# A change to a kernel

A Trainium2 kernel in raw Bass. Each change is traced through the code before it is run; then its result is given, and at the end why.

## The kernel

This version passes the check below. Parts that the changes do not touch are left out, as marked.

~~~python
from contextlib import ExitStack
import concourse.bass as bass
import numpy as np
from concourse import mybir
P = 128
F32 = mybir.dt.float32
U32 = mybir.dt.uint32
I32 = mybir.dt.int32
ALU = mybir.AluOpType
ACT = mybir.ActivationFunctionType
AX = mybir.AxisListType.X
EPS = 1e-5
class Signal:
    def __init__(self, sem, per, unit=1):
        self.sem, self.per, self.unit = sem, per, unit
    def at(self, b, k=None):
        k = self.per - 1 if k is None else k
        return (b * self.per + (k + 1)) * self.unit
def wait(eng, sig, b, k=None):
    if isinstance(b, int) and b < 0:
        return
    eng.wait_ge(sig.sem, sig.at(b, k))
def decoder_layer(nc, x, ctx_in, w_qkv, w_out, wq, bq, wk, bk, wv, bv, wo, bo, router_w, w1, b1, w2, b2, out):
    B, S, D = x.shape
    K2 = ctx_in.shape[1]
    E, _, F = w1.shape
    H = 16
    DH = D // H
    SEG = 128
    NSEG = S // SEG
    KEYS = SEG // 2
    KC = D // P
    FC = F // P
    HH = H // KC
    NT = B * S // P
    TPB = S // P
    NTILE = NT + E - 1
    SCALE = float(DH) ** -0.5
    CH = -(-HH * K2 // P)
    LASTROWS = HH * K2 - (CH - 1) * P
    G0 = [min(c * P // (2 * K2), HH // 2 - 2) for c in range(CH)]
    assert (KC, NSEG, TPB, HH, DH, SEG // 2 * HH) == (2, 2, 2, 8, 16, 512) and 4 * K2 <= 512
    for g in range(HH // 2):
        lo, hi = 2 * g * K2 // P, (2 * (g + 1) * K2 - 1) // P
        assert hi == lo + 1 and all(0 <= g - G0[c] <= 1 for c in (lo, hi))
    with ExitStack() as top:
        def alloc(stack, name, shape, dt=F32):
            return stack.enter_context(nc.sbuf_tensor(name, shape, dt))
        def psum(name, shape):
            return top.enter_context(nc.psum_tensor(name, shape, F32))
        def signal(name, per, unit=1):
            return Signal(top.enter_context(nc.semaphore(name)), per, unit)
        ps_s = psum("ps_s", [P, 2, 512])
        ps_t = psum("ps_t", [P, 2, 512])
        ps_m = psum("ps_m", [P, 2, 512])
        ps_or = psum("ps_or", [P, 2, 512])
        ps_o, ps_r = ps_or[:, 0, :], ps_or[:, 1, :]
        w1s = alloc(top, "w1s", [P, E, KC, F])
        w2s = alloc(top, "w2s", [P, E, FC, D])
        logits = alloc(top, "logits", [P, NT, E])
        ident = alloc(top, "ident", [P, P])
        ones = alloc(top, "ones", [P, P])
        b1t = alloc(top, "b1t", [P, E * FC])
        eps = alloc(top, "eps", [P, 1])
        neg_half = alloc(top, "neg_half", [P, 1])
        with ExitStack() as part1:
            def sb1(name, shape, dt=F32):
                return alloc(part1, name, shape, dt)
            wqkv_s = sb1("wqkv_s", [P, KC, 3 * D])
            wout_s = sb1("wout_s", [P, KC, D])
            wT = sb1("wT", [P, 4, KC, D])
            router_s = sb1("router_s", [P, KC, E])
            bq_s = sb1("bq_s", [P, KC])
            bk_s = sb1("bk_s", [P, KC])
            bv_s = sb1("bv_s", [P, KC])
            bo_s = sb1("bo_s", [P, D])
            kmask = sb1("kmask", [P, HH])
            vmask = sb1("vmask", [P, CH, 64])
            xs = sb1("xs", [P, TPB, D])
            xres = sb1("xres", [P, TPB, D])
            xT = sb1("xT", [P, KC, S])
            xkT = sb1("xkT", [P, KC, NSEG, 2, KEYS])
            qT = sb1("qT", [P, KC, S])
            kT = sb1("kT", [P, KC, NSEG, KEYS])
            kblk = sb1("kblk", [P, KC, NSEG, HH, KEYS])
            vA = sb1("vA", [P, NSEG, D])
            prob = sb1("prob", [P, 2, 1024])
            probT = sb1("probT", [P, 2, 1024])
            mx = sb1("mx", [P, 2, H])
            den = sb1("den", [P, 2, H])
            rden = sb1("rden", [P, 2, H])
            rden_s = sb1("rden_s", [P, 2, H, DH])
            r_s = sb1("r_s", [P, 2 * P])
# ... lines 94 to 104 left out
            x1r = sb1("x1r", [P, TPB, D])
            x1T = sb1("x1T", [P, KC, S])
            qxT = sb1("qxT", [P, KC, S])
            ctx_s = sb1("ctx_s", [P, D])
# ... lines 109 to 112 left out
            x2s = sb1("x2s", [P, TPB, D])
            x2T = sb1("x2T", [P, KC, S])
        w_raw = [prob, probT]
        NG = NT * E
        XR = 4
        with ExitStack() as part2:
            def sb2(name, shape, dt=F32):
                return alloc(part2, name, shape, dt)
# ... lines 121 to 166 left out
        x2_dram = nc.dram_tensor("x2_rows", (B * S, D), F32, kind="Internal").ap()
# ... lines 168 to 179 left out
        UN = {"a": 2, "x": 4}
# ... lines 181 to 193 left out
        JN = {"xT": 2, "q": 2, "k": 1, "v": 2, "oa": 2, "x1T": 2, "ctxT": 1, "kx": 1, "qx": 2, "vx": 3, "ox": 2,
              "x2T": 2, "rt": 2}
        computed = {j: signal(f"computed_{j}", n) for j, n in JN.items()}
        taken = {j: signal(f"taken_{j}", n) for j, n in JN.items()}
# ... lines 198 to 208 left out
            part1_signals += group.values()
        pool2 = signal("pool2", 1)
        dve2 = signal("dve2", 1)
        exp2_done = signal("exp2_done", 1)
        counts_done = signal("counts_done", 1)
        hot_done = signal("hot_done", 1)
        entry_done = signal("entry_done", 1)
        hot_used = signal("hot_used", 1)
        table_done = signal("table_done", 1)
        table_ready = signal("table_ready", 1)
        f_names = ("idx_g_made", "idx_s_made", "xgT_done", "xgT_copied", "h_done", "h_copied", "hT_done", "gelu_done", "y_done",
                   "bias_added", "res_done", "st3_done", "mv3_done", "ve3_done", "rs3_done", "ln3_done")
        f = {n: signal(n, 1) for n in f_names}
        gathered = [signal(f"gathered{m}", 1, 16) for m in range(XR)]
        b2_loaded = [signal(f"b2_loaded{m}", 1, 16) for m in range(XR)]
        stored = [signal(f"stored{m}", 1, 16) for m in range(XR)]
        def wait_ring(eng, ring, g, m, behind=0):
            wait(eng, ring[(m - behind) % XR], g + (m - behind) // XR)
        def exists(b):
            return not isinstance(b, int) or 0 <= b < B
        JOBS = [
            [("ctxT", 0, 2), ("ox", 0, 3), ("kx", 0, 2), ("x1T", 1, 2)],
            [("qx", 0, 2), ("qx", 1, 2)],
            [("ox", 1, 3), ("vx", 0, 2), ("vx", 1, 2), ("vx", 2, 2)],
            [("oa", 0, 1), ("x2T", 0, 3), ("xT", 0, 0), ("xT", 1, 0), ("rt", 0, 3)],
            [("oa", 1, 1), ("q", 0, 0), ("q", 1, 0), ("k", 0, 0)],
            [("x2T", 1, 3), ("v", 0, 0), ("v", 1, 0), ("x1T", 0, 1), ("rt", 1, 3)],
        ]
        FLAT = [j for step in JOBS for j in step]
        assert len(FLAT) % 2 == 0
        UNITS = [("a", 0), ("a", 1), ("x", 0), ("x", 1), ("x", 2), ("x", 3)]
        LAG = {"a": 1, "x": 2}
        LAST_LAG = 3
        FIRST_FULL = LAST_LAG + 1
        def job_before(n, i):
            for back in range(2, 4 * len(FLAT), 2):
                m, it = (n - back) % len(FLAT), i + (n - back) // len(FLAT)
                if exists(it - FLAT[m][2]):
                    return FLAT[m][0], FLAT[m][1], it - FLAT[m][2]
            return None
        def unit_at(n, i):
            it = i + n // 6
            kind, k = UNITS[n % 6]
            return kind, k, it - LAG[kind], (n % 6) % 2
        def unit_before(n, i, by):
            for back in range(by, 24, by):
                u = unit_at(n - back, i)
                if exists(u[2]):
                    return u[:3]
            return None
        def wait_for(eng, signals, event):
            if event is not None:
                wait(eng, signals[event[0]], event[2], event[1])
        def bank_of(n):
            return ps_m[:, n % 2, 0:256]
        def jobs_of(step, i):
            start = sum(len(s) for s in JOBS[:step])
            for n, (job, k, lag) in enumerate(JOBS[step], start):
                if exists(i - lag):
                    yield n, job, k, i - lag
        block = top.enter_context(nc.Block())
        DVE_LEXP, DVE_ONEHOT, POOL2 = 3, 7, 4
        out_rows = out.rearrange("b s d -> (b s) d")
        def tail_of_part1(eng):
            for sig in part1_signals:
                wait(eng, sig, B - 1)
        N_LOADS = 12
        def for_tiles(eng, one, extra):
            first, last = 2 * XR, (NTILE - 2) // XR * XR
            for j in range(first):
                one(j, j // XR, j % XR)
            with eng.Fori(first // XR, last // XR) as g:
                for m in range(XR):
                    one(g * XR + m, g, m)
            for j in range(last, NTILE + extra):
                one(j, j // XR, j % XR)
        def loop_batches(eng, iteration):
            for i in range(FIRST_FULL):
                iteration(eng, i)
            with eng.Fori(FIRST_FULL, B) as i:
                iteration(eng, i)
            for i in range(B, B + LAST_LAG):
                iteration(eng, i)
        def settled(eng):
            eng.sem_inc(carried.sem, 1)
        def sp_iteration(sp, i):
            p, a, c, z = i, i - 1, i - 2, i - 3
            if exists(a):
                wait(sp, taken["oa"], a - 1, 1)
                sp.dma_start(xres[:], x_tiles(a)).then_inc(xres_loaded.sem, 16)
                wait(sp, computed["ctxT"], a - 1)
                sp.dma_start(ctx_s[0:K2, :], row_of(ctx_in, a)).then_inc(ctx_loaded.sem, 16)
            if exists(z):
                wait(sp, ln_done[2], z, 0)
                sp.dma_start(x2_tile(z, 0), x2s[:, 0, :]).then_inc(x2_stored[0].sem, 16)
                wait(sp, ln_done[2], z, 1)
                sp.dma_start(x2_tile(z, 1), x2s[:, 1, :]).then_inc(x2_stored[1].sem, 16)
            if not isinstance(i, int) or i < B - 1:
                wait(sp, computed["xT"], p)
                sp.dma_start(xs[:], x_tiles(p + 1)).then_inc(x_loaded.sem, 16)
        def row_of(t, b):
            if isinstance(b, int):
                return t[b]
            return t[bass.ds(b, 1)].rearrange("a s d -> (a s) d")
        def x_tiles(b):
            return row_of(x, b).rearrange("(t p) d -> p t d", p=P)
        def x2_tile(b, t):
            v = x2_dram.rearrange("(b t p) d -> b t p d", t=TPB, p=P)
            if isinstance(b, int):
                return v[b, t]
            return v[bass.ds(b, 1), t].rearrange("a p d -> (a p) d")
        def load_experts(sp, e):
            if isinstance(e, int):
                d1, d2, s1, s2 = w1s[:, e], w2s[:, e], w1[e], w2[e]
            else:
                d1 = w1s[:, bass.ds(e, 1)].rearrange("p a c f -> p (a c) f")
                d2 = w2s[:, bass.ds(e, 1)].rearrange("p a c f -> p (a c) f")
                s1 = w1[bass.ds(e, 1)].rearrange("a d f -> (a d) f")
                s2 = w2[bass.ds(e, 1)].rearrange("a d f -> (a d) f")
            sp.dma_start(d1, s1.rearrange("(c p) f -> p c f", p=P)).then_inc(experts_loaded.sem, 16)
            sp.dma_start(d2, s2.rearrange("(c p) d -> p c d", p=P)).then_inc(experts_loaded.sem, 16)
        @block.sync
        def _(sp):
            def load(dst, src):
                sp.dma_start(dst, src).then_inc(w_loaded.sem, 16)
            sp.dma_start(xs[:], x_tiles(0)).then_inc(x_loaded.sem, 16)
            load(wqkv_s[:], w_qkv.rearrange("(c p) n -> p c n", p=P))
            for n, w in enumerate((wq, wk, wv, wo)):
                raw = w_raw[n // 2][:, n % 2, 0:KC * D].rearrange("p (c d) -> p c d", c=KC)
                load(raw, w.rearrange("(c p) d -> p c d", p=P))
            load(wout_s[:], w_out.rearrange("(c p) n -> p c n", p=P))
            load(router_s[:], router_w.rearrange("(c p) n -> p c n", p=P))
            for dst, src in ((bq_s, bq), (bk_s, bk), (bv_s, bv)):
                with nc.allow_non_contiguous_dma("a bias of 256 values, by partition"):
                    load(dst[:], src.rearrange("(c p) -> p c", p=P))
            load(bo_s[:], bo.rearrange("(a d) -> a d", a=1).to_broadcast([P, D]))
            load(oTa[0:E * FC, 0, 0:P], b1.rearrange("e (c p) -> (e c) p", p=P))
            early = E - (B - 1 - FIRST_FULL)
            for i in range(FIRST_FULL):
                sp_iteration(sp, i)
                if i < early:
                    load_experts(sp, i)
            with sp.Fori(FIRST_FULL, B - 1) as i:
                sp_iteration(sp, i)
                load_experts(sp, i - (FIRST_FULL - early))
            for i in range(B - 1, B + LAST_LAG):
                sp_iteration(sp, i)
            sp.wait_ge(table_ready.sem, 2)
            def b2_load(j, g, m):
                e = sp.value_load(e_i[0:1, j:j + 1] if isinstance(j, int) else e_i[0:1, bass.ds(j, 1)],
                                  min_val=0, max_val=E - 1)
                wait(sp, f["bias_added"], j - XR)
                src = b2[bass.ds(e, 1), :].to_broadcast([P, D])
                sp.dma_start(b2r[:, m, :], src).then_inc(b2_loaded[m].sem, 16)
            for_tiles(sp, b2_load, 0)
        def transpose(dst, src):
            return nc.tensor.transpose(dst, src, ident[:])
        def pe_scores(pe, n, i):
            kind, k, b, par = unit_at(n, i)
            if not exists(b):
                return
            wait_for(pe, sub_done, unit_before(n, i, 1))
            if kind == "a":
                wait(pe, taken["q"], b)
                wait(pe, kblk_made, b)
                for h in range(KC):
                    last = nc.tensor.matmul(ps_s[:, h, :], qT[:, h, k * SEG:(k + 1) * SEG],
                                            kblk[:, h, k].rearrange("p h k -> p (h k)"), start=True, stop=True)
            else:
                wait(pe, taken["qx"], b)
                wait(pe, kxblk_made, b)
                t, h = k // 2, k % 2
                for q in range(2):
                    last = nc.tensor.matmul(ps_s[:, q, 0:4 * K2], qxT[:, h, t * P:(t + 1) * P],
                                            kxblk[:, h, 4 * q:4 * q + 4].rearrange("p h k -> p (h k)"),
                                            start=True, stop=True)
            last.then_inc(sc_done[kind].sem, 1)
        def pe_probT(pe, n, i):
            kind, k, b, par = unit_at(n, i)
            if not exists(b):
                return
            wait(pe, exp_done[kind], b, k)
            wait_for(pe, pT_copied, unit_before(n, i, 1))
            width = H * KEYS if kind == "a" else HH * K2
            for c in range(-(-width // P)):
                cols = min(P, width - c * P)
                last = transpose(ps_t[0:cols, c // 4, (c % 4) * P:(c % 4) * P + P],
                                 prob[:, par, c * P:c * P + cols])
            last.then_inc(pT_done[kind].sem, 1)
        def pe_attend(pe, n, i):
            kind, k, b, par = unit_at(n, i)
            if not exists(b):
                return
            wait_for(pe, norm_done, unit_before(n, i, 1))
            wait(pe, spread_done[kind], b, k)
            for h in range(KC if kind == "a" else 1):
                last = transpose(ps_r[:, h * P:(h + 1) * P],
                                 rden_s[:, par, h * HH:(h + 1) * HH].rearrange("p h d -> p (h d)"))
            last.then_inc(r_done[kind].sem, 1)
            wait(pe, pT_copied[kind], b, k)
            if kind == "a":
                wait(pe, taken["v"], b)
                for pair in range(H // 2):
                    g, h = pair % 4, pair // 4
                    last = nc.tensor.matmul(ps_o[32 * g:32 * g + 32, h * P:(h + 1) * P],
                                            vA[:, k, 32 * pair:32 * pair + 32],
                                            probT[:, par, pair * P:(pair + 1) * P], start=True, stop=True)
            else:
                wait(pe, taken["vx"], b)
                h = k % 2
                for part in range(2):
                    for g in range(HH // 2):
                        c = 2 * g * K2 // P + part
                        rows = LASTROWS if c == CH - 1 else P
                        off = 32 * (g - G0[c])
                        last = nc.tensor.matmul(ps_o[32 * g:32 * g + 32, 0:P], vX[0:rows, c, h, off:off + 32],
                                                probT[0:rows, par, c * P:(c + 1) * P],
                                                start=(part == 0), stop=(part == 1))
            last.then_inc(pv_done[kind].sem, 1)
        def pe_job(pe, n, job, k, b, i):
            dst = bank_of(n)
            wait_for(pe, taken, job_before(n, i))
            def project(lhs, rhs, dst=dst, width=D):
                for c in range(KC):
                    last = nc.tensor.matmul(dst[:, 0:width], lhs(c), rhs(c), start=(c == 0), stop=(c == KC - 1))
                return last
            cols = slice(k * P, (k + 1) * P)
            if job == "xT":
                wait(pe, x_loaded, b)
                for c in range(KC):
                    last = transpose(dst[:, c * P:(c + 1) * P], xs[:, k, c * P:(c + 1) * P])
            elif job == "x1T":
                wait(pe, ln_done[1], b, k)
                for c in range(KC):
                    last = transpose(dst[:, c * P:(c + 1) * P], x1[:, k, c * P:(c + 1) * P])
            elif job == "x2T":
                wait(pe, ln_done[2], b, k)
                for c in range(KC):
                    last = transpose(dst[:, c * P:(c + 1) * P], x2s[:, k, c * P:(c + 1) * P])
            elif job == "ctxT":
                wait(pe, ctx_loaded, b)
                for c in range(KC):
                    last = nc.tensor.transpose(dst[:, c * P:c * P + K2], ctx_s[0:K2, c * P:(c + 1) * P],
                                               ident[0:K2, 0:K2])
            elif job == "q":
                wait(pe, taken["xT"], b)
                last = project(lambda c: wqkv_s[:, c, cols], lambda c: xT[:, c, :])
            elif job == "k":
                for h in range(KC):
                    last = project(lambda c: wqkv_s[:, c, D + h * P:D + (h + 1) * P],
                                   lambda c: xkT[:, c, :, 0, :], dst[:, h * P:], P)
            elif job == "v":
                wait(pe, taken["xT"], b)
                last = project(lambda c: xkT[:, c, k].rearrange("p w k -> p (w k)"),
                               lambda c: wqkv_s[:, c, 2 * D:3 * D])
            elif job == "oa":
                wait(pe, norm_done["a"], b, k)
                last = project(lambda c: oTa[:, c, cols], lambda c: wout_s[:, c, :])
            elif job == "qx":
                wait(pe, taken["x1T"], b)
                last = project(lambda c: wT[:, 0, c, cols], lambda c: x1T[:, c, :])
            elif job == "kx":
                wait(pe, taken["ctxT"], b)
                for h in range(KC):
                    last = project(lambda c: wT[:, 1, c, h * P:(h + 1) * P],
                                   lambda c: ctxT3[:, c].rearrange("p r k -> p (r k)")[:, 0:P], dst[:, h * P:], P)
            elif job == "vx":
                wait(pe, taken["ctxT"], b)
                for m, ch in enumerate(range(2 * k, min(2 * k + 2, CH))):
                    off = ch * P % K2
                    last = project(
                        lambda c: ctxT3[:, c].rearrange("p r k -> p (r k)")[:, off:off + P],
                        lambda c: wT[:, 2, c].rearrange("p (h j) -> p h j", h=KC)[:, :, 32 * G0[ch]:32 * G0[ch] + 64],
                        dst[:, m * P:], P)
            elif job == "ox":
                wait(pe, norm_done["x"], b, 2 * k + 1)
                last = project(lambda c: oTx[:, c, cols], lambda c: wT[:, 3, c, :])
            elif job == "rt":
                wait(pe, taken["x2T"], b, k)
                last = project(lambda c: x2T[:, c, cols], lambda c: router_s[:, c, :], dst, E)
            last.then_inc(computed[job].sem, 1)
        def pe_iteration(pe, i):
            for s in range(6):
                pe_scores(pe, s, i)
                pe_probT(pe, s - 1, i)
                pe_attend(pe, s - 2, i)
                for n, job, k, b in jobs_of(s, i):
                    pe_job(pe, n, job, k, b, i)
        @block.tensor
        def _(pe):
            pe.wait_ge(w_loaded.sem, 16 * N_LOADS)
            pe.wait_ge(consts_ready.sem, 1)
            for n in range(4):
                raw = w_raw[n // 2][:, n % 2, 0:KC * D].rearrange("p (c d) -> p c d", c=KC)
                ps = (ps_s, ps_t)[n // 2][:, n % 2, :]
                for c in range(KC):
                    for r in range(KC):
                        last = transpose(ps[:, c * D + r * P:c * D + (r + 1) * P], raw[:, r, c * P:(c + 1) * P])
            nc.tensor.transpose(ps_o[:, 0:E * FC], oTa[0:E * FC, 0, 0:P],
                                ident[0:E * FC, 0:E * FC]).then_inc(wT_ready.sem, 1)
            pe.wait_ge(wT_drained.sem, 1)
            for c in range(KC):
                last = nc.tensor.matmul(ps_m[:, 0, 0:D], bv_s[:, c:c + 1].to_broadcast([P, P]), wT[:, 3, c, :],
                                        start=(c == 0), stop=(c == KC - 1))
            last.then_inc(wT_ready.sem, 1)
            pe.wait_ge(bo_ready.sem, 1)
            loop_batches(pe, pe_iteration)
            pe.wait_ge(pool2.sem, POOL2)
            pe.wait_ge(dve2.sem, DVE_ONEHOT)
            hot = onehot[:].rearrange("p t e -> p (t e)")
            nc.tensor.matmul(ps_s[:, 0, 0:NG], tri[:], hot, start=True, stop=True)
            nc.tensor.matmul(ps_s[:, 1, 0:NG], ones[:], hot, start=True, stop=True).then_inc(counts_done.sem, 1)
            pe.wait_ge(entry_done.sem, 1)
            for t in range(NT):
# ... lines 523 to 528 left out
            def gathered_rows(j, g, m):
                wait_ring(pe, gathered, g, m)
                wait(pe, f["xgT_copied"], j - 2)
                for c in range(KC):
                    last = transpose(ps_or[:, m % 2, c * P:(c + 1) * P], xg[:, m, c * P:(c + 1) * P])
                last.then_inc(f["xgT_done"].sem, 1)
            def expert_of(j):
                return pe.value_load(e_i[0:1, j:j + 1] if isinstance(j, int) else e_i[0:1, bass.ds(j, 1)],
                                     min_val=0, max_val=E - 1)
            def one(j, g, m):
                if not isinstance(j, int) or 1 <= j <= NTILE:
                    wait(pe, f["h_copied"], j - 1)
                    wait(pe, f["gelu_done"], j - 3)
# ... lines 542 to 544 left out
                    last.then_inc(f["hT_done"].sem, 1)
                if not isinstance(j, int) or j < NTILE:
                    e = expert_of(j)
                    wait(pe, f["xgT_copied"], j)
# ... lines 549 to 553 left out
                    last.then_inc(f["h_done"].sem, 1)
                if not isinstance(j, int) or j + 1 < NTILE:
                    gathered_rows(j + 1, g + (m + 1) // XR, (m + 1) % XR)
                if not isinstance(j, int) or 1 <= j <= NTILE:
# ... lines 558 to 566 left out
            for_tiles(pe, one, 1)
        def act_probT(act, n, i):
            kind, k, b, par = unit_at(n, i)
            if not exists(b):
                return
            wait(act, pT_done[kind], b, k)
            wait_for(act, pv_done, unit_before(n, i, 2))
            if kind == "a":
                last = nc.scalar.copy(probT[:, par, :], ps_t[:].rearrange("p b n -> p (b n)"))
            else:
                nc.scalar.copy(probT[:, par, 0:512], ps_t[:, 0, :])
                last = nc.scalar.copy(probT[0:LASTROWS, par, 512:640], ps_t[0:LASTROWS, 1, 0:P])
            last.then_inc(pT_copied[kind].sem, 1)
        def act_spread(act, n, i):
            kind, k, b, par = unit_at(n, i)
            if not exists(b):
                return
            heads = H if kind == "a" else HH
            wait(act, rec_done[kind], b, k)
            wait_for(act, r_done, unit_before(n, i, 2))
            nc.scalar.copy(rden_s[:, par, 0:heads],
                           rden[:, par, 0:heads, None].to_broadcast([P, heads, DH])).then_inc(
                               spread_done[kind].sem, 1)
        def act_rden(act, n, i):
            kind, k, b, par = unit_at(n, i)
            if not exists(b):
                return
            wait(act, r_done[kind], b, k)
            wait_for(act, norm_done, unit_before(n, i, 1))
            width = KC * P if kind == "a" else P
            nc.scalar.copy(r_s[:, 0:width], ps_r[:, 0:width]).then_inc(r_copied[kind].sem, 1)
        def act_exp(act, n, i):
            kind, k, b, par = unit_at(n, i)
            if not exists(b):
                return
            width = H * KEYS if kind == "a" else HH * K2
            wait(act, sub_done[kind], b, k)
            nc.scalar.activation(prob[:, par, 0:width], prob[:, par, 0:width], ACT.Exp,
                                 scale=SCALE).then_inc(exp_done[kind].sem, 1)
        def act_take(act, n, job, k, b):
            src = bank_of(n)
            wait(act, computed[job], b, k)
            pair = src.rearrange("p (c n) -> p c n", c=KC)
            cols = slice(k * P, (k + 1) * P)
            if job == "xT":
                wait(act, computed["q"], b - 1)
                wait(act, computed["v"], b - 1)
                nc.scalar.copy(xT[:, :, cols], pair)
                grid = pair.rearrange("p c (r o k e) -> p c r o k e", o=2, k=8, e=2)
                dst = xkT[:, :, k].rearrange("p c w (r o k) -> p c w r o k", o=2, k=8)
                for o in range(2):
                    for c in range(KC):
                        keys = grid[:, c, None, :, o, :, o].to_broadcast([P, 2, SEG // 32, 8])
                        last = nc.scalar.copy(dst[:, c, :, :, o, :], keys)
            elif job == "q":
                wait(act, sc_done["a"], b - 1)
                last = nc.scalar.copy(qT[:, k, :], src)
            elif job == "k":
                wait(act, kblk_made, b - 1)
                last = nc.scalar.copy(kT[:].rearrange("p c s k -> p (c s k)"), src)
            elif job == "v":
                wait(act, pv_done["a"], b - 1)
                dst = vA[:, k, :].rearrange("p (g o d) -> p g o d", o=2, d=DH)
                s4 = src.rearrange("p (g o d) -> p g o d", o=2, d=DH)
                for o in range(2):
                    rows = slice(o * KEYS, (o + 1) * KEYS)
                    last = nc.scalar.copy(dst[rows, :, o, :], s4[rows, :, o, :])
            elif job == "x1T":
                wait(act, computed["qx"], b - 1)
                last = nc.scalar.copy(x1T[:, :, cols], pair)
            elif job == "ctxT":
                wait(act, computed["kx"], b - 1)
                wait(act, computed["vx"], b - 1)
                for c in range(KC):
                    last = nc.scalar.copy(ctxT3[:, c], pair[:, c, None, 0:K2].to_broadcast([P, 3, K2]))
            elif job == "kx":
                wait(act, kxblk_made, b - 1)
                for c in range(KC):
                    last = nc.scalar.activation(kxT[:, c, :], pair[:, c, 0:K2], ACT.Identity, bias=bk_s[:, c:c + 1])
            elif job == "qx":
                wait(act, sc_done["x"], b - 1)
                last = nc.scalar.activation(qxT[:, k, :], src, ACT.Identity, bias=bq_s[:, k:k + 1])
            elif job == "x2T":
                wait(act, computed["rt"], b - 1, k)
                last = nc.scalar.copy(x2T[:, :, cols], pair)
            elif job == "rt":
                t = b * TPB + k
                dst = logits[:, t, :] if isinstance(t, int) else logits[:, bass.ds(t, 1), :].rearrange("p a e -> p (a e)")
                last = nc.scalar.copy(dst, src[:, 0:E])
            last.then_inc(taken[job].sem, 1)
        BY_DVE = ("oa", "ox", "vx")
        def act_iteration(act, i):
            for s in range(6):
                act_probT(act, s - 1, i)
                act_rden(act, s - 2, i)
                act_spread(act, s - 1, i)
                mine = [j for j in jobs_of(s, i) if j[1] not in BY_DVE]
                for j in mine[:1]:
                    act_take(act, *j)
                act_exp(act, s, i)
                for j in mine[1:]:
                    act_take(act, *j)
        @block.scalar
        def _(act):
            act.wait_ge(wT_ready.sem, 1)
            for n in range(4):
                ps = (ps_s, ps_t)[n // 2][:, n % 2, :]
                nc.scalar.copy(wT[:, n].rearrange("p c d -> p (c d)"), ps)
            nc.scalar.copy(b1t[:], ps_o[:, 0:E * FC]).then_inc(wT_drained.sem, 1)
            act.wait_ge(consts_ready.sem, 1)
            loop_batches(act, act_iteration)
            act.wait_ge(dve2.sem, DVE_LEXP)
            nc.scalar.activation(lexp[:].rearrange("p t e -> p (t e)"), tmp_a[:].rearrange("p t e -> p (t e)"),
                                 ACT.Exp).then_inc(exp2_done.sem, 1)
            act.wait_ge(table_ready.sem, 2)
            def rows_copy(j, m):
                wait(act, f["xgT_done"], j)
                wait(act, f["h_done"], j - 2)
                nc.scalar.copy(xgT[:, m % 2, :], ps_or[:, m % 2, 0:D]).then_inc(f["xgT_copied"].sem, 1)
            def one(j, g, m):
                if not isinstance(j, int) or 1 <= j <= NTILE:
                    e = act.value_load(e_i[0:1, j - 1:j] if isinstance(j, int) else e_i[0:1, bass.ds(j - 1, 1)],
                                       min_val=0, max_val=E - 1)
                    wait(act, f["hT_done"], j - 1)
                    wait(act, f["y_done"], j - 3)
                    for c in range(FC):
                        last = nc.scalar.activation(hT[:, (m - 1) % 2, c, :],
                                                    ps_t[:, (m - 1) % 2, c * P:(c + 1) * P], ACT.Gelu,
                                                    bias=b1t[:, bass.ds(e * FC + c, 1)])
                    last.then_inc(f["gelu_done"].sem, 1)
                if not isinstance(j, int) or j + 1 < NTILE:
                    rows_copy(j + 1, m + 1)
            rows_copy(0, 0)
            for_tiles(act, one, 1)
        def unit_views(kind, par):
            if kind == "a":
                return (ps_s[:].rearrange("p b (h k) -> p (b h) k", k=KEYS),
                        prob[:, par, :].rearrange("p (h k) -> p h k", k=KEYS), H, mx[:, par, :],
                        mx[:, par, :, None].to_broadcast([P, H, KEYS]))
            return (ps_s[:, :, 0:4 * K2].rearrange("p b (h k) -> p b h k", k=K2),
                    prob[:, par, 0:HH * K2].rearrange("p (b h k) -> p b h k", b=2, k=K2), HH,
                    mx[:, par, 0:HH].rearrange("p (b h) -> p b h", b=2),
                    mx[:, par, 0:HH].rearrange("p (b h) -> p b h", b=2)[:, :, :, None].to_broadcast([P, 2, 4, K2]))
        def dve_softmax(dve, n, i):
            kind, k, b, par = unit_at(n, i)
            if not exists(b):
                return
            s, p, _, m, mb = unit_views(kind, par)
            wait(dve, sc_done[kind], b, k)
            nc.vector.tensor_reduce(m, s, axis=AX, op=ALU.max).then_inc(max_done[kind].sem, 1)
            wait(dve, max_done[kind], b, k)
            wait_for(dve, pT_done, unit_before(n, i, 2))
            nc.vector.tensor_tensor(p, s, mb, ALU.subtract).then_inc(sub_done[kind].sem, 1)
        def dve_denominator(dve, n, i):
            kind, k, b, par = unit_at(n, i)
            if not exists(b):
                return
            heads, width = (H, KEYS) if kind == "a" else (HH, K2)
            wait(dve, exp_done[kind], b, k)
            nc.vector.tensor_reduce(den[:, par, 0:heads],
                                    prob[:, par, 0:heads * width].rearrange("p (h k) -> p h k", k=width),
                                    axis=AX, op=ALU.add).then_inc(sum_done[kind].sem, 1)
            wait(dve, sum_done[kind], b, k)
            wait_for(dve, spread_done, unit_before(n, i, 2))
            nc.vector.reciprocal(rden[:, par, 0:heads], den[:, par, 0:heads]).then_inc(rec_done[kind].sem, 1)
        def dve_normalise(dve, n, i):
            kind, k, b, par = unit_at(n, i)
            if not exists(b):
                return
            wait(dve, pv_done[kind], b, k)
            wait(dve, r_copied[kind], b, k)
            if kind == "a":
                wait(dve, computed["oa"], b - 1, k)
                last = nc.vector.tensor_tensor(oTa[:, :, k * SEG:(k + 1) * SEG],
                                               ps_o[:, 0:256].rearrange("p (c n) -> p c n", c=KC),
                                               r_s[:].rearrange("p (c n) -> p c n", c=KC), ALU.mult)
            else:
                t, h = k // 2, k % 2
                wait(dve, computed["ox"], b - 1, t)
                last = nc.vector.tensor_tensor(oTx[:, h, t * P:(t + 1) * P], ps_o[:, 0:P], r_s[:, 0:P], ALU.mult)
            last.then_inc(norm_done[kind].sem, 1)
        def dve_take(dve, n, job, k, b):
            src = bank_of(n)
            wait(dve, computed[job], b, k)
            if job == "vx":
                wait(dve, pv_done["x"], b - 1)
                chunks = slice(2 * k, min(2 * k + 2, CH))
                m = chunks.stop - chunks.start
                nc.vector.tensor_tensor(vX[:, chunks], src[:, 0:m * P].rearrange("p (c h j) -> p c h j", c=m, h=KC),
                                        vmask[:, chunks, None, :].to_broadcast([P, m, KC, 64]),
                                        ALU.mult).then_inc(taken[job].sem, 1)
                return
            which = 1 if job == "oa" else 2
            s = sums(which, k)
            q = 2 * (which - 1) + k
            if job == "oa":
                wait(dve, xres_loaded, b)
                add = xres[:, k, :]
            else:
                wait(dve, x1r_made, b)
                add = x1r[:, k, :]
            nc.vector.tensor_tensor(s[:], src, add, ALU.add).then_inc(taken[job].sem, 1)
            wait(dve, taken[job], b, k)
            nc.vector.bn_stats(st[:, q, :], s[:]).then_inc(stats_done[which].sem, 1)
            wait(dve, stats_done[which], b, k)
            wait(dve, eps_added[which], b - 1, k)
            settled(dve)
            nc.vector.bn_aggr(mv[:, q, :], st[:, q, :]).then_inc(mean_done[which].sem, 1)
        def sums(which, k):
            return ((sum1, sum1b), (sum2, sum2b))[which - 1][k]
        def dve_layernorm(dve, which, k, b):
            if not exists(b):
                return
            q = 2 * (which - 1) + k
            wait(dve, rstd_done[which], b, k)
            if which == 1:
                wait(dve, computed["x1T"], b - 1, 1)
                wait(dve, x1r_made, b - 1)
                dst = x1
            else:
                wait(dve, computed["x2T"], b - 1, k)
                wait(dve, x2_stored[k], b - 1)
                dst = x2s
            nc.vector.tensor_scalar(dst[:, k, :], sums(which, k)[:], mv[:, q, 0:1], rstd[:, q:q + 1],
                                    ALU.subtract, ALU.mult).then_inc(ln_done[which].sem, 1)
        def dve_iteration(dve, i):
            for s in range(6):
                dve_denominator(dve, s - 1, i)
                dve_softmax(dve, s, i)
                if s in (4, 5):
                    dve_layernorm(dve, 1, s - 4, i - 1)
                if s in (1, 3):
                    dve_layernorm(dve, 2, s // 2, i - 3)
                dve_normalise(dve, s - 2, i)
                for n, job, k, b in jobs_of(s, i):
                    if job in BY_DVE:
                        dve_take(dve, n, job, k, b)
        @block.vector
        def _(dve):
            nc.vector.memset(vA[:].rearrange("p s d -> p (s d)"), 0.0)
            nc.vector.memset(eps[:], EPS)
            nc.vector.memset(neg_half[:], -0.5).then_inc(dve2.sem, 1)
            dve.wait_ge(wT_ready.sem, 2)
            dve.wait_ge(w_loaded.sem, 16 * N_LOADS)
            nc.vector.tensor_tensor(bo_s[:], ps_m[:, 0, 0:D], bo_s[:], ALU.add).then_inc(bo_ready.sem, 1)
            dve.wait_ge(consts_ready.sem, 1)
            loop_batches(dve, dve_iteration)
            chain = [1]
            def link(ins):
                chain[0] += 1
                ins.then_inc(dve2.sem, 1)
                dve.wait_ge(dve2.sem, chain[0])
                return chain[0]
            flat = lambda t: t[:].rearrange("p a b -> p (a b)")
            tail_of_part1(dve)
            dve.wait_ge(pool2.sem, POOL2)
            link(nc.vector.tensor_reduce(lmax[:], logits[:], axis=AX, op=ALU.max))
            n = link(nc.vector.tensor_tensor(tmp_a[:], logits[:], lmax[:, :, None].to_broadcast([P, NT, E]),
                                             ALU.subtract))
            assert n == DVE_LEXP
            link(nc.vector.tensor_tensor(onehot[:], logits[:], lmax[:, :, None].to_broadcast([P, NT, E]),
                                         ALU.is_equal))
# ... lines 829 to 909 left out
            for_tiles(dve, one, 3)
        def pool_rstd(pool, which, k, b):
            if not exists(b):
                return
            q = 2 * (which - 1) + k
            wait(pool, mean_done[which], b, k)
            wait(pool, ln_done[which], b - 1, k)
            nc.gpsimd.tensor_tensor(ve[:, q:q + 1], mv[:, q, 1:2], eps[:], ALU.add).then_inc(eps_added[which].sem, 1)
            wait(pool, eps_added[which], b, k)
            nc.gpsimd.tensor_tensor(rstd[:, q:q + 1], ve[:, q:q + 1], neg_half[:], ALU.pow).then_inc(
                rstd_done[which].sem, 1)
        def pool_iteration(pool, i):
            p, a, c, z = i, i - 1, i - 2, i - 3
            pool_rstd(pool, 2, 0, z)
            if exists(c):
                wait(pool, taken["kx"], c)
                wait(pool, sc_done["x"], c - 1)
                for h in range(KC):
# ... lines 928 to 931 left out
            if exists(c):
                wait(pool, ln_done[1], c)
                wait(pool, taken["ox"], c - 1)
                nc.gpsimd.tensor_tensor(x1r[:], x1[:], bo_s[:, None, :].to_broadcast([P, TPB, D]),
                                        ALU.add).then_inc(x1r_made.sem, 1)
# ... lines 937 to 949 left out
            def link(ins):
                made[0] += 1
                ins.then_inc(consts_made.sem, 1)
                pool.wait_ge(consts_made.sem, made[0])
# ... lines 954 to 992 left out
            def column(c, j):
                return table[:, c, j:j + 1] if isinstance(j, int) else table[:, c, bass.ds(j, 1)]
            def gather(j, g, m):
                wait(pool, f["res_done"], j - XR)
                wait(pool, f["xgT_done"], j - XR)
                wait_ring(pool, gathered, g, m, XR)
                nc.gpsimd.tensor_copy(idx_g[:, m:m + 1], column(0, j)).then_inc(f["idx_g_made"].sem, 1)
                wait(pool, f["idx_g_made"], j)
                settled(pool)
                nc.gpsimd.indirect_dma_start(xg[:, m, :], None, x2_dram,
                                             bass.IndirectOffsetOnAxis(ap=idx_g[:, m:m + 1], axis=0),
                                             bounds_check=B * S - 1, oob_is_err=False).then_inc(gathered[m].sem, 16)
# ... lines 1005 to 1030 left out
_INS = ["x", "ctx_1024", "L0_attn_W_qkv", "L0_attn_W_out", "L0_xattn_Wq", "L0_xattn_bq", "L0_xattn_Wk",
        "L0_xattn_bk", "L0_xattn_Wv", "L0_xattn_bv", "L0_xattn_Wo", "L0_xattn_bo", "L0_ffn_router_w", "L0_ffn_w1",
        "L0_ffn_b1", "L0_ffn_w2", "L0_ffn_b2"]
def kernel(**inputs):
# ... lines 1035 to 1038 left out
    for name in _INS:
        a = np.ascontiguousarray(inputs[name])
        arrays[f"in_{name}"] = a
        args.append(nc.dram_tensor(f"in_{name}", a.shape, mybir.dt.from_np(a.dtype), kind="ExternalInput").ap())
    shape = inputs["x"].shape
    args.append(nc.dram_tensor("out", shape, mybir.dt.float32, kind="ExternalOutput").ap())
# ... lines 1045 to 1048 left out
~~~

## The check

Each version is built for the chip and then run in the instruction-level simulator with its race detector on. The run must end, and the outputs must be finite and agree with the reference within bounds. A version can fail by a data race, a semaphore race, a deadlock, NaN or inf, wrong values, a read of memory that it has not written, or a refusal by the build. The simulator fills memory that was never written with NaN and refuses most reads of bytes that still belong to an earlier tile. The race detector takes semaphore waits and drains, with what follows from them, as order. Queue order serves between TensorE's matmuls and transposes, except in the row-tile case below; on another engine it does not order a compute instruction's write after an earlier compute instruction's read, whatever the distance. It also counts as data races, when nothing orders them, two engines on one PSUM bank and 32-partition quadrant, reads included; two matmuls from different row tiles of one tiling mode into one bank and quadrant; and two Pool instructions in which different Q7 cores both read or both write the same 16 partitions, the cores being counted from each operand's start partition. A wait on an engine's compute instruction covers its earlier compute instructions. Most reads of SBUF or PSUM bytes last written under another tensor's name are refused, padding included.

## Change 1, to the kernel above

~~~diff
--- before.py
+++ after.py
@@ -69,7 +69,7 @@
             wqkv_s = sb1("wqkv_s", [P, KC, 3 * D])
             wout_s = sb1("wout_s", [P, KC, D])
             wT = sb1("wT", [P, 4, KC, D])
-            router_s = sb1("router_s", [P, KC, E])
+            router_s = sb1("router_s", [P, KC, 64])
             bq_s = sb1("bq_s", [P, KC])
             bk_s = sb1("bk_s", [P, KC])
             bv_s = sb1("bv_s", [P, KC])
@@ -227,13 +227,17 @@
         def exists(b):
             return not isinstance(b, int) or 0 <= b < B
         JOBS = [
-            [("ctxT", 0, 2), ("ox", 0, 3), ("kx", 0, 2), ("x1T", 1, 2)],
-            [("qx", 0, 2), ("qx", 1, 2)],
-            [("ox", 1, 3), ("vx", 0, 2), ("vx", 1, 2), ("vx", 2, 2)],
-            [("oa", 0, 1), ("x2T", 0, 3), ("xT", 0, 0), ("xT", 1, 0), ("rt", 0, 3)],
-            [("oa", 1, 1), ("q", 0, 0), ("q", 1, 0), ("k", 0, 0)],
-            [("x2T", 1, 3), ("v", 0, 0), ("v", 1, 0), ("x1T", 0, 1), ("rt", 1, 3)],
+            [("ctxT", 0, 2), ("ox", 0, 3), ("x1T", 1, 2), ("kx", 0, 2)],
+            [("qx", 0, 2), ("qx", 1, 2), ("x2T", 0, 3)],
+            [("vx", 0, 2), ("ox", 1, 3), ("vx", 1, 2), ("vx", 2, 2)],
+            [("xT", 0, 0), ("oa", 0, 1), ("xT", 1, 0), ("rt", 0, 3)],
+            [("q", 0, 0), ("oa", 1, 1), ("k", 0, 0), ("q", 1, 0)],
+            [("v", 0, 0), ("x2T", 1, 3), ("v", 1, 0), ("x1T", 0, 1), ("rt", 1, 3)],
         ]
+        PE_ORDER = ("scores", "job", "probT", "job", "attend")
+        ACT_ORDER = ("job", "probT", "spread", "job", "rden", "exp")
+        DVE_ORDER = ("softmax", "denominator", "layernorm", "normalise")
+        LN_STEPS = {4: (1, 0), 5: (1, 1), 1: (2, 0), 3: (2, 1)}
         FLAT = [j for step in JOBS for j in step]
         assert len(FLAT) % 2 == 0
         UNITS = [("a", 0), ("a", 1), ("x", 0), ("x", 1), ("x", 2), ("x", 3)]
@@ -337,7 +341,7 @@
                 raw = w_raw[n // 2][:, n % 2, 0:KC * D].rearrange("p (c d) -> p c d", c=KC)
                 load(raw, w.rearrange("(c p) d -> p c d", p=P))
             load(wout_s[:], w_out.rearrange("(c p) n -> p c n", p=P))
-            load(router_s[:], router_w.rearrange("(c p) n -> p c n", p=P))
+            load(router_s[:, :, 0:E], router_w.rearrange("(c p) n -> p c n", p=P))
             for dst, src in ((bq_s, bq), (bk_s, bk), (bv_s, bv)):
                 with nc.allow_non_contiguous_dma("a bias of 256 values, by partition"):
                     load(dst[:], src.rearrange("(c p) -> p c", p=P))
@@ -485,15 +489,22 @@
                 last = project(lambda c: oTx[:, c, cols], lambda c: wT[:, 3, c, :])
             elif job == "rt":
                 wait(pe, taken["x2T"], b, k)
-                last = project(lambda c: x2T[:, c, cols], lambda c: router_s[:, c, :], dst, E)
+                last = project(lambda c: x2T[:, c, cols], lambda c: router_s[:, c, :], dst, 64)
             last.then_inc(computed[job].sem, 1)
         def pe_iteration(pe, i):
             for s in range(6):
-                pe_scores(pe, s, i)
-                pe_probT(pe, s - 1, i)
-                pe_attend(pe, s - 2, i)
-                for n, job, k, b in jobs_of(s, i):
-                    pe_job(pe, n, job, k, b, i)
+                jobs = list(jobs_of(s, i))
+                for what in PE_ORDER:
+                    if what == "scores":
+                        pe_scores(pe, s, i)
+                    elif what == "probT":
+                        pe_probT(pe, s - 1, i)
+                    elif what == "attend":
+                        pe_attend(pe, s - 2, i)
+                    elif what == "job" and jobs:
+                        pe_job(pe, *jobs.pop(0), i)
+                for job in jobs:
+                    pe_job(pe, *job, i)
         @block.tensor
         def _(pe):
             pe.wait_ge(w_loaded.sem, 16 * N_LOADS)
@@ -657,15 +668,20 @@
         BY_DVE = ("oa", "ox", "vx")
         def act_iteration(act, i):
             for s in range(6):
-                act_probT(act, s - 1, i)
-                act_rden(act, s - 2, i)
-                act_spread(act, s - 1, i)
                 mine = [j for j in jobs_of(s, i) if j[1] not in BY_DVE]
-                for j in mine[:1]:
-                    act_take(act, *j)
-                act_exp(act, s, i)
-                for j in mine[1:]:
-                    act_take(act, *j)
+                for what in ACT_ORDER:
+                    if what == "probT":
+                        act_probT(act, s - 1, i)
+                    elif what == "rden":
+                        act_rden(act, s - 2, i)
+                    elif what == "spread":
+                        act_spread(act, s - 1, i)
+                    elif what == "exp":
+                        act_exp(act, s, i)
+                    elif what == "job" and mine:
+                        act_take(act, *mine.pop(0))
+                for job in mine:
+                    act_take(act, *job)
         @block.scalar
         def _(act):
             act.wait_ge(wT_ready.sem, 1)
@@ -791,19 +807,25 @@
                                     ALU.subtract, ALU.mult).then_inc(ln_done[which].sem, 1)
         def dve_iteration(dve, i):
             for s in range(6):
-                dve_denominator(dve, s - 1, i)
-                dve_softmax(dve, s, i)
-                if s in (4, 5):
-                    dve_layernorm(dve, 1, s - 4, i - 1)
-                if s in (1, 3):
-                    dve_layernorm(dve, 2, s // 2, i - 3)
-                dve_normalise(dve, s - 2, i)
-                for n, job, k, b in jobs_of(s, i):
-                    if job in BY_DVE:
-                        dve_take(dve, n, job, k, b)
+                mine = [j for j in jobs_of(s, i) if j[1] in BY_DVE]
+                for what in DVE_ORDER:
+                    if what == "denominator":
+                        dve_denominator(dve, s - 1, i)
+                    elif what == "softmax":
+                        dve_softmax(dve, s, i)
+                    elif what == "layernorm" and s in LN_STEPS:
+                        which, k = LN_STEPS[s]
+                        dve_layernorm(dve, which, k, i - (1 if which == 1 else 3))
+                    elif what == "normalise":
+                        dve_normalise(dve, s - 2, i)
+                    elif what == "job" and mine:
+                        dve_take(dve, *mine.pop(0))
+                for job in mine:
+                    dve_take(dve, *job)
         @block.vector
         def _(dve):
             nc.vector.memset(vA[:].rearrange("p s d -> p (s d)"), 0.0)
+            nc.vector.memset(router_s[:, :, E:], 0.0)
             nc.vector.memset(eps[:], EPS)
             nc.vector.memset(neg_half[:], -0.5).then_inc(dve2.sem, 1)
             dve.wait_ge(wT_ready.sem, 2)
~~~

### Trace

1. Hunks in order.
   - `router_s` widens from E to 64 columns.
   - JOBS is reordered, and `x2T` 0 moves from step 3 to step 1. Bank numbers `n % 2`, `job_before` partners and `computed`/`taken` orders follow.
   - The router DMA now writes `router_s[:, :, 0:E]`.
   - The `rt` matmul becomes 64 wide in `ps_m`.
   - `pe_iteration` runs scores, job, probT, job, attend, then remaining jobs.
   - `act_iteration` runs job, probT, spread, job, rden, exp, then remaining jobs.
   - `dve_iteration` runs softmax, denominator, layernorm, normalise, then its jobs.
   - A DVE memset writes `router_s[:, :, E:]`.

2. `router_s`: are all 64 columns written before `rt` reads them? The DMA writes 0:E and the memset writes E:64, which are disjoint bytes. PE waits `w_loaded` at `16 * N_LOADS`, still 12 loads. It also waits `bo_ready`, which a DVE instruction after the memset increments, and a wait on an engine's compute instruction covers its earlier compute instructions. Growth is KC*(64-E)*4, under 512 bytes per partition. ACT reads only `src[:, 0:E]`, and 64 fp32 columns fit one bank.

3. FLAT has 4+3+4+4+4+5 = 24 jobs, even as the assert wants. Steps start at n = 0, 4, 7, 11, 15, 19. The k order within each job name is kept (q 0,1; vx 0,1,2; x2T 0 at step 1, 1 at step 5), so the `Signal.at` counts still match.

4. DVE buffers: does softmax ahead of denominator lose an order?
   - `prob[par]` is rewritten by softmax(s). Its DVE reader, denominator(s-2), ran in step s-1 and ended on `wait(dve, sum_done[kind], b, k)`. The PE reader is covered by `pT_done`.
   - `mx` is rewritten after `sc_done`, and PE issued those scores only after the previous unit's `sub_done`.
   - `den[par]` is rewritten after `exp_done`. ACT still runs spread(s-1), with its `rec_done` wait, before exp(s).
   
   All three stay ordered.

5. ACT buffers: rden now follows spread. `r_s` is guarded by `norm_done` of the unit before, `rden_s` by `r_done` two units back, and `probT` by `pv_done`. None of these waits relied on the old sequence.

6. `x2T` 0 at step 1: PE waits `ln_done[2]` for i-3, k=0. DVE runs that layernorm in step 1 ahead of normalise, and its mean comes from `ox` 0 in step 0. Pool's first act of the iteration is `pool_rstd(pool, 2, 0, z)`. PE reaches the job last in its step, so this closes. Part of `pool_iteration` is left out.

7. Job `k` has no wait on `xT` of its own. In step 4 the list is q0, oa1, k, q1, and q0 waits `taken["xT"]` first on the same queue, so `xkT` is ready.

8. Steady state: can a job placed before attend wait for a DVE take of the same step? DVE jobs come after normalise(s-2), which waits `pv_done` from attend(s-2) and `r_copied` from rden(s-2). So PE's first two jobs and ACT's first two must not depend on a DVE job of that step.
   - Step 0: ctxT n=0, ox n=1, x1T n=2, kx n=3. ACT's second is x1T, bank partner ctxT, taken by ACT itself; kx (partner ox) comes after rden.
   - Step 2: vx0 n=7, ox1 n=8, vx1 n=9, vx2 n=10. PE's early pair is vx0 and ox1, with partners qx1 (n=5) and x2T0 (n=6) from step 1.
   - Step 3: xT0 n=11, oa0 n=12, xT1 n=13, rt0 n=14. ACT's second, xT1, has partner xT0; rt0 (partner oa0) is last.
   - Step 4: k n=17 has partner q0 n=15; q1 n=18 (partner oa1) is last.
   - Step 5 holds no DVE job.
   
   The full iterations contain no cycle.

9. The prologue differs. `loop_batches` runs i = 0 to 3 with integers, and `jobs_of` yields only jobs where `exists(i - lag)`, so the list that `jobs.pop(0)` takes from is shorter there. At i=0, step 3 gives xT0, xT1 and step 4 gives q0, k, q1, with no DVE job. At i=1, step 3 gives xT0, oa0, xT1 and step 4 is full. Neither puts a DVE-dependent job early.

10. At i=2, step 2, `("ox", 1, 3)` has b = -1 and drops out. The list is vx0 (n=7), vx1 (n=9), vx2 (n=10), all with b=0. PE_ORDER then gives scores(2), vx0, probT(1), **vx1**, attend(0), vx2. Does vx1 wait for something after attend? `bank_of(9)` is bank 1, as is `bank_of(7)`. `job_before(9, 2)` with back=2 finds m=7, it=2, `exists(0)` true, and returns ("vx", 0, 0). PE thus waits `taken["vx"]` at value 1.

11. Who raises `taken["vx"]` to 1? Only `dve_take` for vx0 at i=2, step 2. DVE_ORDER has no "job", so `for job in mine` runs after `dve_normalise(dve, 0, 2)`. Unit 0 at i=2 is `("a", 0)` with b = 2 - 1 = 1, which exists, since `FIRST_FULL` of 4 with the loop up to B presumes B above 4. It waits `pv_done["a"]` at (1, 0), value 3. The only producer is `pe_attend(pe, 0, 2)`, queued on PE behind vx1.

12. Could another path release it? `pv_done["a"]` reached 2 from batch 0 at i=1; value 3 needs exactly this attend. The Trainium skill's TensorE page says matmuls start and complete in program order, and only weight loads are pulled ahead, so attend cannot overtake the blocked wait. The cycle is PE vx1 → DVE vx0 take → DVE normalise(a0, b=1) → PE attend(0) → PE vx1. It holds on every schedule. The earlier kernel issued attend before all jobs of the step.

13. The `router_s`, buffer-reuse and steady-state checks close. The one finding is the i=2, step 2 cycle, where the missing `ox` slides vx1 into the slot before attend. No race or bad read was found ahead of it, so the forecast is that the engines stop there, waiting on each other.

Verdict before the run: it deadlocks (chance of passing: 3 in 100).

### Result

The version deadlocked.

~~~text
DeadlockException: Deadlock detected!
simulate(): machine quiescent with 5 timeline(s) still parked — deadlock:
  Core 0: PE waits for DVE, DVE waits for PE.
  The program has branches, so an instruction said to be still to come may never run.
  Core 0: PE is stuck at I-691 (EventSemaphore, just before kernel.py:437): taken_vx (Sem161) is 0 and must be >= 1. DVE I-4822 (TensorTensor, kernel.py:771) would add 1, but comes 2 instructions after I-4819, where DVE is stuck; 14 more instructions would add to it.
  Core 0: DVE is stuck at I-4819 (EventSemaphore, just before kernel.py:756): pv_done_a (Sem121) is 2 and must be >= 3. PE I-709 (Matmult, kernel.py:417) would add 1, but comes 16 instructions after I-691, where PE is stuck; 7 more instructions would add to it.
  Core 0: PL is stuck at I-6104 (EventSemaphore, just before kernel.py:939): mean_done1 (Sem170) is 2 and must be >= 3. DVE I-4849 (BNStatsAggregate, kernel.py:790) would add 1, but comes 17 instructions after I-4819, where DVE is stuck; 7 more instructions would add to it.
  Core 0: ACT is stuck at I-3365 (EventSemaphore, just before kernel.py:608): r_done_a (Sem119) is 2 and must be >= 3. PE I-699 (Matmult, kernel.py:369) would add 1, but comes 7 instructions after I-691, where PE is stuck; 7 more instructions would add to it.
  Core 0: SP is stuck at I-80 (DMACopy, kernel.py:312): computed_xT (Sem139) is 4 and must be >= 6. PE I-722 (Matmult, kernel.py:369) would add 1, but comes 25 instructions after I-691, where PE is stuck; 5 more instructions would add to it.
~~~

## Trying a fix

Trace steps 10 to 12 found this: PE I-691 waits for `taken_vx` 1, which DVE I-4822 would add behind I-4819. That waits for `pv_done_a` 3, from PE I-709. `jobs.pop(0)` counts surviving jobs; slots must count full-step places, on ACT too: at i=B, `rt` 0 rises ahead of `act_rden`.

~~~diff
--- before.py
+++ after.py
@@ -271,4 +271,8 @@
                 if exists(i - lag):
                     yield n, job, k, i - lag
+        def slots_of(step, i, mine):
+            present = {j[0]: j for j in jobs_of(step, i)}
+            start = sum(len(s) for s in JOBS[:step])
+            return [present.get(n) for n, j in enumerate(JOBS[step], start) if mine(j[0])]
         block = top.enter_context(nc.Block())
         DVE_LEXP, DVE_ONEHOT, POOL2 = 3, 7, 4
@@ -494,5 +498,5 @@
         def pe_iteration(pe, i):
             for s in range(6):
-                jobs = list(jobs_of(s, i))
+                jobs = slots_of(s, i, lambda name: True)
                 for what in PE_ORDER:
                     if what == "scores":
@@ -503,6 +507,8 @@
                         pe_attend(pe, s - 2, i)
                     elif what == "job" and jobs:
-                        pe_job(pe, *jobs.pop(0), i)
-                for job in jobs:
+                        job = jobs.pop(0)
+                        if job is not None:
+                            pe_job(pe, *job, i)
+                for job in filter(None, jobs):
                     pe_job(pe, *job, i)
         @block.tensor
@@ -669,5 +675,5 @@
         def act_iteration(act, i):
             for s in range(6):
-                mine = [j for j in jobs_of(s, i) if j[1] not in BY_DVE]
+                mine = slots_of(s, i, lambda name: name not in BY_DVE)
                 for what in ACT_ORDER:
                     if what == "probT":
@@ -680,6 +686,8 @@
                         act_exp(act, s, i)
                     elif what == "job" and mine:
-                        act_take(act, *mine.pop(0))
-                for job in mine:
+                        job = mine.pop(0)
+                        if job is not None:
+                            act_take(act, *job)
+                for job in filter(None, mine):
                     act_take(act, *job)
         @block.scalar
~~~

At i=2, step 2, the absent `ox` keeps its slot empty and `vx` 1 follows attend. At i=B, step 3, `rt` 0 stays behind attend on PE and behind rden and exp on ACT. Prologue and epilogue become the full order with jobs missing, and the full order closes. Bank parities and signal counts do not move. The remaining risk is a Pool wait in the left-out lines, or a fault in the new orders that the deadlock hid; both look small. Chance of passing: 88 in 100.

The patched version passed the check.

The run confirms that the patched version ends with correct values and no race; it was not run on a chip. The patch cures the cycle. In the first and last iterations it gives up handing an early place to a later job. The ACT hunk was not tested alone. `dve_iteration` keeps the same `mine.pop(0)` on a filtered list, harmless while `DVE_ORDER` holds no "job"; it should be mended before one is added.

## Why change 1 failed

The rule comes from the code: an early place is safe only for a job none of whose waits depends, directly or through other engines, on an instruction behind it in the same queue. Step 8 of the trace checked this for the jobs that hold the early places in the full step. A list filtered by `exists(i - lag)` voids that check, because a missing job moves later ones forward; some of those are still safe there, as `xT` 1 is at i=0, and `vx` 1 at i=2 is not. Before the change, `pe_attend` came before all jobs of a step on PE, and `act_rden` before all jobs on ACT.

A chip would hang too: the semaphore waits are part of the program, and the hang page of the Trainium skill lists unsatisfiable waits as a cause.

The trace in hindsight. Steps 10 to 12 decided it.

Step 6 is false in "PE reaches the job last in its step". At i = B+2 both qx jobs have b = B and drop out, so x2T 0 was the first job in the failing version, ahead of `pe_attend`, which still has a unit to do there. No cycle follows there from the printed lines. In the patched version its place is again the third.

The trace did not walk the drain. At i = B, step 3, both xT jobs drop out, so on PE rt 0 landed before attend(1) and waited for `taken["oa"]`, which DVE raises after normalise(1). That is a second cycle of the same kind, which no run reached. On ACT the same job landed before `act_rden`, whose `r_copied` normalise(1) also needs, so mending PE alone would have left a cycle there. The fixed places on both engines remove both.

Step 6 left part of `pool_iteration` open; the passing run brought no fault from it. Step 11 presumed the size of B, which is not printed; the message confirms that batch 1 exists.

To carry over. When jobs are dealt into fixed places of an in-order engine queue, walk the first and last iterations, where jobs are absent. Check on each engine whether a later job slides ahead of an instruction that one of its own waits depends on, directly or through other engines. Here the dependence ran through the taker of its PSUM bank's previous job.
